# A change to a kernel

A Trainium2 kernel in raw Bass. Each change is traced through the code before it is run; then its result is given, and at the end why.

## The inputs

From the reference program:

~~~python
kernel_name = 'mk_gnn_ffn_d1_gnn_r8_90c850'
~~~

The reference program's inputs, by name, type and shape:

~~~text
x: float32 [1250, 768]
src: int32 [40000]
dst: int32 [40000]
L0_gnn_W1: float32 [768, 768]
L0_gnn_att_src1: float32 [768]
L0_gnn_att_dst1: float32 [768]
L0_gnn_b1: float32 [768]
L0_gnn_W2: float32 [768, 768]
L0_gnn_att_src2: float32 [768]
L0_gnn_att_dst2: float32 [768]
L0_gnn_b2: float32 [768]
L0_ffn_Wqk: float32 [768, 1536]
L0_ffn_bqk: float32 [1536]
L0_ffn_Wv: float32 [3, 768, 256]
L0_ffn_bv: float32 [3, 256]
L0_ffn_conv_w: float32 [256, 1, 3]
L0_ffn_conv_b: float32 [256]
L0_ffn_glob: float32 [4, 256]
L0_ffn_pos_bias: float32 [64, 64]
L0_ffn_Wg1: float32 [768, 32]
L0_ffn_bg1: float32 [32]
L0_ffn_Wg2: float32 [32, 3]
L0_ffn_bg2: float32 [3]
L0_ffn_Wp: float32 [768, 768]
L0_ffn_bp: float32 [768]
~~~

## The kernel

This version passes the check below. Parts that the changes do not touch are left out, as marked.

~~~python
import numpy as np
import concourse.bass as bass
from concourse import mybir
from contextlib import ExitStack
F32 = mybir.dt.float32
F32R = mybir.dt.float32r
BF16 = mybir.dt.bfloat16
FP16 = mybir.dt.float16
I32 = mybir.dt.int32
U16 = mybir.dt.uint16
BYTES = {F32: 4, F32R: 4, I32: 4, BF16: 2, FP16: 2, U16: 2}
ALU = mybir.AluOpType
ACT = mybir.ActivationFunctionType
AX = mybir.AxisListType
N = 1250
E = 40000
D = 768
HEADS = 3
HD = D // HEADS
GATE = 32
T = 125
NT = N // T
P = 128
KC = D // P
HALF = D // 2
HC = HD // P
G = 80
GE = E // G
ET = GE // T
W = 20
WP = (N + W - 1) // W
CTW = N + W
ACT_COLUMNS = 9
SHARES = 6
# ... lines 35 to 40 stand in the diff
NEG_SLOPE = 0.2
FAR = -1e30
ROUND = 12582912.0
WB = HD
WG = WB + GATE
BLOCKS = 3 * HEADS
SPAN = ((0, 418), (418, 416), (834, 416))
BANK = 512
SCALE = HD ** -0.5
TURNED_PARTS = (slice(0, 4), slice(4, NT))
Y_LOADS = (range(0, 1), range(1, 3), range(3, 8), range(8, 9), range(9, 10))
PARTS = ((1, 0), (0, 1), (0, 0))
HIGH_FIRST = ((0, 0), (0, 1), (1, 0))
class Own:
    def __init__(self, eng, sem):
        self.eng, self.sem, self.base, self.n = eng, sem, 0, 0
    def mark(self, ins):
        ins.then_inc(self.sem, 1)
        self.n += 1
    def wait(self):
        self.eng.wait_ge(self.sem, self.base + self.n)
    def done(self, ins):
        self.mark(ins)
        self.wait()
    def enter(self, i, steps):
        kept = (self.base, self.n, steps)
        self.base, self.n = self.base + self.n + i * steps, 0
        return kept
    def leave(self, kept, times):
        base, n, steps = kept
        assert self.n == steps, (self.n, steps)
        self.base, self.n = base, n + times * steps
def program(nc, x, src, dst, gnn, ffn, out):
    ctx = ExitStack()
    with ctx:
# ... lines 76 to 94 left out
        small = sb("small", [P, 8], F32, after("stat"))
        flag = sb("flag", [1, 1], I32, after("small"))
# ... lines 97 to 115 left out
        oh_src = sb("oh_src", [T, RING, ET, OHS], BF16, after("minus_half"))
        oh_win = sb("oh_win", [T, RING, ET, NT * W], BF16, after("oh_src"))
        countsT = sb("countsT", [T, NT, CTW], U16, after("oh_win"))
        iota = sb("iota", [T, NT * W], FP16, after("countsT"))
        bases = sb("bases", [1, G], I32, after("iota"))
# ... lines 121 to 124 left out
        tab_low = sb("tab_low", [T, G, ET, 2], FP16, after("Wraw"))
        tab_win = sb("tab_win", [T, G, ET, 2], FP16, after("tab_low"))
        tab_dst = sb("tab_dst", [T, ET, G], F32, after("tab_win"))
        tab_high = sb("tab_high", [T, ET, G], F32, after("tab_dst"))
        e0 = tensors["H_hi"][0]
        dst_i = sb("dst_i", [G, GE], I32, e0)
        src_i = sb("src_i", [G, GE], I32, e0 + 4096)
        dst_f = sb("dst_f", [G, GE], F32, e0 + 2 * 4096)
        src_high = sb("src_high", [G, GE], F32, e0 + 3 * 4096)
        src_low = sb("src_low", [G, GE], F32, e0 + 4 * 4096)
        rel = sb("rel", [G, GE], F32, e0 + 5 * 4096)
        win = sb("win", [G, GE], F32, e0 + 6 * 4096)
        iota_i = sb("iota_i", [T, NT * W], I32, e0 + 7 * 4096)
        attb = sb("attb", [P, 2, D], F32, e0 + 8 * 4096)
        junk_w = sb("junk_w", [P, D], F32, e0 + 10 * 4096)
        tab_rel = sb("tab_rel", [T, ET, G], F32, tensors["h_raw"][0])
        tab_ok = sb("tab_ok", [T, ET, G], F32, after("tab_rel"))
        tab_to = sb("tab_to", [T, ET, G], F32, tensors["xt_raw"][0])
# ... lines 143 to 208 left out
        PS = ctx.enter_context(nc.psum_tensor("PS", [P, 8, 512], F32))
        def blocks(bank, n):
            return PS[:, bank:bank + (n + 3) // 4, :].rearrange("p b (q c) -> p (b q) c", c=P)[:, 0:n, :]
        def bank(b, rows, cols):
            return PS[0:rows, b, 0:cols]
# ... lines 214 to 228 left out
        onehots_ready, group_counted, window_free = (sem(s) for s in
            ("onehots_ready", "group_counted", "window_free"))
        countsT_filled, countsT_ready = sem("countsT_filled"), sem("countsT_ready")
# ... lines 232 to 239 left out
        LAYER = [{name: sem(f"{name}_{l}") for name in (
            "bias_in", "slope_ready", "asb_turned", "asb_ready", "line_ready", "arg_ready", "exp_ready",
            "probs_ready", "probs_turned", "pt_hi", "pt_lo", "rows_done", "rows_out", "rows_turned",
            "xt_hi", "xt_lo", "msgs_done", "msgs_out")} for l in range(2)]
# ... lines 244 to 270 left out
        def act_first_line(l):
            nc.scalar.wait_ge(LAYER[l]["asb_ready"], 1)
            nc.scalar.wait_ge(LAYER[l]["slope_ready"], 1)
            act_slope_line(l, 0)
        def act_slope_line(l, d):
            L = LAYER[l]
            nc.scalar.activation(prob[:, :], asb[:, :, :].rearrange("p a b -> p (a b)"), ACT.Identity,
                                 bias=ad_slope[:, bass.ds(d, 1)], scale=NEG_SLOPE).then_inc(L["line_ready"], 1)
        def act_exp_edges(l, d):
            L = LAYER[l]
            nc.scalar.wait_ge(L["arg_ready"], d + 1)
            nc.scalar.activation(prob[:, :], prob[:, :], ACT.Exp).then_inc(L["exp_ready"], 1)
        def act_line(l, d):
            nc.scalar.wait_ge(LAYER[l]["probs_turned"], 2 * d)
            act_slope_line(l, d)
            act_exp_edges(l, d)
        def act_probs_high(l, d):
            L = LAYER[l]
            for h, part in enumerate(TURNED_PARTS):
                nc.scalar.wait_ge(L["probs_turned"], 2 * d + 1 + h)
                nc.scalar.activation(PT[0][:, part, :], blocks(0, NT)[0:T, part, 0:T], ACT.Copy).then_inc(L["pt_hi"], 1)
        def act_rows_high(l, d):
            L = LAYER[l]
            if l == 0:
                nc.scalar.wait_ge(L["rows_turned"], d + 1)
                nc.scalar.activation(XT[0][:, :, :], blocks(0, KC)[:, :, 0:T], ACT.Relu).then_inc(L["xt_hi"], 1)
            else:
                nc.scalar.wait_ge(L["rows_turned"], d + 1)
                nc.scalar.activation(xnT[0][:, :, bass.ds(d * T, T)], blocks(row_bank(l, d), KC)[:, :, 0:T], ACT.Copy).then_inc(L["xt_hi"], 1)
        def act_normalise(d):
            nc.scalar.wait_ge(ln_ready, d + 1)
            nc.scalar.activation(xn2[:, :], rows[:, :], ACT.Identity, bias=ln2[:, 3:4], scale=ln2[:, 2:3]).then_inc(xn2_ready, 1)
        def act_messages_next(l, d):
            L = LAYER[l]
            if l == 0:
                nc.scalar.wait_ge(L["msgs_done"], d + 1)
                to = h_next[:, bass.ds(d, 1), :].rearrange("p a d -> p (a d)")
                nc.scalar.activation(to[:, 0:HALF], bank(5, T, HALF), ACT.Copy)
                nc.scalar.activation(to[:, HALF:D], bank(6, T, HALF), ACT.Copy)
                nc.scalar.activation(asd[:, bass.ds(d, 1), :].rearrange("p a b -> p (a b)"), PS[0:T, 6, HALF:HALF + 2], ACT.Copy).then_inc(L["msgs_out"], 1)
        def act_split(s):
            nc.scalar.wait_ge(LAYER[0]["msgs_out"], s + 2)
            nc.scalar.activation(H[0][:, s, :], h_next[:, s, :], ACT.Copy).then_inc(split_hi, 1)
        def act_attention(l):
            L = LAYER[l]
            act = nc.scalar
            if l == 1:
                act_terms(l)
# ... lines 319 to 329 stand in the diff
                act_rows_high(l, 0)
                with act.Fori(1, NT - 2) as d:
                    act_probs_high(l, d + 1)
                    act_line(l, d + 2)
                    act_messages_next(l, d - 1)
                    act_rows_high(l, d)
                act_probs_high(l, NT - 1)
                for d in (NT - 2, NT - 1):
                    act_messages_next(l, d - 1)
                    act_rows_high(l, d)
                act.wait_ge(L["rows_done"], 2 * NT)
                for s in range(NT - 1):
                    act_split(s)
                act_messages_next(l, NT - 1)
                act_split(NT - 1)
            else:
                act_normalise(0)
                act_weight(0)
                with act.Fori(1, NT - 2) as d:
                    act_probs_high(l, d + 1)
                    act_line(l, d + 2)
                    act_rows_high(l, d - 1)
                    act_normalise(d)
                act_probs_high(l, NT - 1)
                for d in (NT - 2, NT - 1):
                    act_rows_high(l, d - 1)
                    act_normalise(d)
        def counts_of(d):
            return counts[:, bass.ds(d, 1), :].rearrange("p a b -> p (a b)")
        def dve_args(l, d, own):
            L, dve, cnt = LAYER[l], nc.vector, counts_of(d)
            ad = asd[:, bass.ds(d, 1), 1:2].rearrange("p a b -> p (a b)")
            src = asb[:, :, :].rearrange("p a b -> p (a b)")
            own.done(dve.tensor_scalar(far[:, :], cnt, 0.0, FAR, ALU.is_equal, ALU.mult))
# ... lines 364 to 366 left out
            own.done(dve.tensor_tensor_reduce(out=junk[:, :], in0=src, in1=far[:, :], scale=1.0, scalar=-3e38, op0=ALU.add, op1=ALU.max, accum_out=stat[:, 0:1]))
            own.done(dve.tensor_scalar(stat[:, 1:2], stat[:, 0:1], ad, None, ALU.add))
            own.mark(dve.scalar_tensor_tensor(stat[:, 2:3], stat[:, 1:2], NEG_SLOPE, stat[:, 1:2], ALU.mult, ALU.max))
            dve.wait_ge(L["line_ready"], d + 1)
            own.done(dve.scalar_tensor_tensor(prob[:, :], src, ad, prob[:, :], ALU.add, ALU.max))
# ... lines 372 to 388 left out
        def dve_rows_out(l, d):
# ... lines 390 to 396 left out
            for h in range(2):
                part = slice(h * HALF, (h + 1) * HALF)
                dve.wait_ge(L["rows_done"], 2 * d + 1 + h)
                dve.scalar_tensor_tensor(rows[:, part], bank(3 + h, T, HALF), rden[:, bass.ds(d, 1)], other[:, part], ALU.mult, ALU.add).then_inc(L["rows_out"], 1)
        def dve_row_stats(d, own):
# ... lines 402 to 409 left out
            dve.tensor_scalar(ln2[:, 1:2], mv2[:, 1:2], LN_EPS, None, ALU.add).then_inc(var_ready, 1)
        STAT_STEPS = 3
        def dve_rows_low(l, d):
            L, dve = LAYER[l], nc.vector
            dve.wait_ge(L["xt_hi"], d + 1)
            src = blocks(row_bank(l, d), KC)[:, :, 0:T]
            if l == 0:
                dve.scalar_tensor_tensor(XT[1][:, :, :], src, 0.0, XT[0][:, :, :].bitcast(F32), ALU.max, ALU.subtract).then_inc(L["xt_lo"], 1)
            else:
                at = bass.ds(d * T, T)
                dve.tensor_tensor(xnT[1][:, :, at], src, xnT[0][:, :, at].bitcast(F32), ALU.subtract).then_inc(L["xt_lo"], 1)
        def dve_slope(l):
            nc.vector.tensor_scalar(ad_slope[:, :], asd[:, :, 1], NEG_SLOPE, None, ALU.mult).then_inc(LAYER[l]["slope_ready"], 1)
        def dve_attention(l, own):
# ... lines 424 to 431 left out
            if l == 0:
# ... lines 433 to 436 left out
                with dve.Fori(1, NT - 2) as d:
# ... lines 438 to 448 left out
            else:
# ... lines 450 to 452 left out
                with dve.Fori(1, NT - 2) as d:
# ... lines 454 to 472 left out
        def pe_attention(l):
# ... lines 474 to 477 left out
            def turn_probs(d):
                pe.wait_ge(L["probs_ready"], d + 1)
                if isinstance(d, int) and d == 0:
                    pe.wait_ge(L["asb_ready"], 1)
                if l == 0 and (not isinstance(d, int) or d >= 2):
                    pe.wait_ge(L["xt_lo"], d - 1)
                for s in range(NT):
                    last = pe.transpose(blocks(0, NT)[0:T, s, 0:T], prob[:, s * T:(s + 1) * T], ident[0:T, 0:T])
                    if s + 1 in (TURNED_PARTS[0].stop, NT):
                        last.then_inc(L["probs_turned"], 1)
            def mix(d):
                pe.wait_ge(L["pt_hi"], 2 * d + 1)
                for h in range(2):
                    if not isinstance(d, int) or d >= 1:
                        pe.wait_ge(L["rows_out"], 2 * d - 1 + h)
                    for n in range(3 * NT):
                        if h == 0 and n == TURNED_PARTS[1].start:
                            pe.wait_ge(L["pt_hi"], 2 * d + 2)
                        if h == 0 and n == 2 * NT:
                            pe.wait_ge(L["pt_lo"], d + 1)
                        (a, b), s = HIGH_FIRST[n // NT], n % NT
                        last = pe.matmul(bank(3 + h, T, HALF), PT[a][:, s, :], H[b][:, s, h * HALF:(h + 1) * HALF], start=(n == 0), stop=(n == 3 * NT - 1))
                    last.then_inc(L["rows_done"], 1)
            def turn_out(d, n):
                src = rows if l == 0 else xn2
                if l == 0:
                    pe.wait_ge(L["rows_out"], 2 * d + 2)
                    pe.wait_ge(L["pt_lo"], n)
                else:
                    pe.wait_ge(xn2_ready, d + 1)
                    if not isinstance(d, int) or d >= 1:
                        pe.wait_ge(L["xt_lo"], d)
                for k in range(KC):
                    last = pe.transpose(blocks(row_bank(l, d), KC)[:, k, 0:T], src[:, k * P:(k + 1) * P], ident[0:T, 0:T])
                last.then_inc(L["rows_turned"], 1)
            def next_messages(d):
# ... lines 514 to 524 stand in the diff
            if l == 1:
                pe.wait_ge(split_dve, NT // 2)
                pe.wait_ge(split_pool, NT // 2)
            mix(0)
            turn_probs(1)
            if l == 0:
                turn_out(0, 2)
                with pe.Fori(1, NT - 1) as d:
                    mix(d)
                    turn_probs(d + 1)
                    next_messages(d - 1)
                    turn_out(d, d + 2)
                mix(NT - 1)
                next_messages(NT - 2)
                turn_out(NT - 1, NT)
                next_messages(NT - 1)
            else:
                mix(1)
                turn_probs(2)
                turn_out(0, 0)
                with pe.Fori(2, NT - 1) as d:
                    mix(d)
                    turn_probs(d + 1)
                    turn_out(d - 1, 0)
                mix(NT - 1)
                turn_out(NT - 2, 0)
                pe_columns("q", 0, range(0, HC))
                turn_out(NT - 1, 0)
        order = []
        for e in range(HEADS):
            if e == 0:
                order += [("q", e, n) for n in range(HC * 3)]
            order += [("k", e, n) for n in range(HC * 3)] + [("v", e, 0)]
            for i in range(NT):
# ... lines 559 to 578 left out
        def pe_columns(kind, e, groups=range(HC * 3)):
            slot = "qk".index(kind)
            nc.tensor.wait_ge(ws_lo, 3 * e + slot + 1)
            for n in groups:
                b = pe_group((kind, e, n))
                c, start, size = column_group(n)
                for m in range(3 * KC):
                    (x_, y_), k = PARTS[m // KC], m % KC
                    last = nc.tensor.matmul(bank(b, P, size), Ws[x_][slot][:, k, c * P:(c + 1) * P], xnT[y_][:, k, start:start + size],
                                            start=(m == 0), stop=(m == 3 * KC - 1))
                last.then_inc(group_done, 1)
        def pe_values(e, i):
# ... lines 591 to 593 left out
            for m in range(3 * KC):
                (x_, y_), k = PARTS[m // KC], m % KC
                last = nc.tensor.matmul(bank(b, T, width), xnT[x_][:, k, i * T:(i + 1) * T], Ws[y_][2][:, k, 0:width], start=(m == 0), stop=(m == 3 * KC - 1))
            last.then_inc(group_done, 1)
        def pe_scores(e, i):
# ... lines 599 to 603 left out
            for j in range(0, width, BANK):
                size = min(BANK, width - j)
                for m in range(3 * HC):
                    (x_, y_), c = PARTS[m // HC], m % HC
                    last = nc.tensor.matmul(bank(j // BANK, T, size), qT[x_][:, c, i * T:(i + 1) * T], kT[y_][:, c, j:j + size], start=(m == 0), stop=(m == 3 * HC - 1))
# ... lines 609 to 617 left out
        def pe_weighted(e, i):
# ... lines 619 to 621 left out
            for m in range(3 * (i + 1)):
                (x_, y_), s = PARTS[m // (i + 1)], m % (i + 1)
                last = nc.tensor.matmul(bank(b, T, HD), pT[x_][:, s, :], vs[y_][:, s, :], start=(m == 0), stop=(m == 3 * (i + 1) - 1))
# ... lines 625 to 632 left out
        def pe_ffn(pe):
            pe_columns("q", 0, range(HC, 2 * HC))
            pe.wait_ge(LAYER[1]["xt_lo"], NT)
# ... lines 636 to 657 left out
        def act_column_group(kind, e, n):
# ... lines 659 to 662 left out
            nc.scalar.activation(to[:, c, start:start + size], bank(6 + u % 2, P, size), ACT.Identity, bias=bias_col(kind, e, c)).then_inc(group_hi, 1)
# ... lines 664 to 672 left out
        def act_values(e, i):
            u = USE["v", e, i]
            nc.scalar.wait_ge(group_done, u + 1)
            nc.scalar.activation(vs[0][:, i, :], bank(6 + u % 2, T, HD), ACT.Copy).then_inc(group_hi, 1)
# ... lines 677 to 724 left out
        def dve_column_group(kind, e, n):
# ... lines 726 to 729 left out
            nc.vector.scalar_tensor_tensor(to[1][:, c, start:start + size], bank(6 + u % 2, P, size), bias_col(kind, e, c),
                                           to[0][:, c, start:start + size].bitcast(F32), ALU.add, ALU.subtract).then_inc(group_free, 1)
# ... lines 732 to 734 left out
        def dve_first_queries(own):
# ... lines 736 to 738 left out
            def queries(groups):
                for n in groups:
# ... lines 741 to 743 left out
                    dve.tensor_scalar(q_raw[:, c, 1 + start:1 + start + size], bank(6 + u % 2, P, size), bias_col("q", 0, c), None, ALU.add).then_inc(group_free, 1)
# ... lines 745 to 749 left out
        def conv_tap(c, tap, own):
            dve, x_ = nc.vector, q_raw[:, c, tap:tap + N]
            if tap == 1:
                own.done(dve.tensor_scalar(pexp[:, :], x_, conv_wc[:, c, 1:2], conv_bc[:, c:c + 1], ALU.mult, ALU.add))
            elif tap == 0:
                own.done(dve.scalar_tensor_tensor(pexp[:, :], x_, conv_wc[:, c, 0:1], pexp[:, :], ALU.mult, ALU.add))
            else:
                dve.scalar_tensor_tensor(pexp[:, :], x_, conv_wc[:, c, 2:3], pexp[:, :], ALU.mult, ALU.add).then_inc(conv_ready, 1)
# ... lines 758 to 785 left out
        def dve_values(e, i):
            u = USE["v", e, i]
            nc.vector.wait_ge(group_hi, HIGH["v", e, i] + 1)
            if e == 0:
                nc.vector.tensor_tensor(gate_h[:, i, :], PS[0:T, 6 + u % 2, HD:WG], bg1_b[:, :], ALU.add)
            nc.vector.tensor_tensor(vs[1][:, i, :], bank(6 + u % 2, T, HD), vs[0][:, i, :].bitcast(F32), ALU.subtract).then_inc(group_free, 1)
        def dve_max(e, i, own):
# ... lines 793 to 795 left out
            own.done(dve.tensor_tensor(s[:, i * T:seen(i)], s[:, i * T:seen(i)], tri[:, :], ALU.add))
# ... lines 797 to 801 left out
        def dve_weighted(e, i, own):
# ... lines 803 to 807 left out
            dve.scalar_tensor_tensor(ys_out[:, m % 2, :], bank(6 + u % 2, T, HD), att_den[:, 2 + r:3 + r],
                                     bv_b[:, e * HD:(e + 1) * HD], ALU.mult, ALU.add).then_inc(group_free, 1)
# ... lines 810 to 814 left out
        def gate_over_sum(to, own):
            dve = nc.vector
            own.done(dve.tensor_tensor(gate_c[:, 0, :], gate_e[:, 0, :], gate_e[:, 1, :], ALU.add))
            own.done(dve.tensor_tensor(gate_c[:, 0, :], gate_c[:, 0, :], gate_e[:, 2, :], ALU.add))
            own.done(dve.reciprocal(gate_c[:, 0, :], gate_c[:, 0, :]))
            return dve.tensor_tensor(to[:, :, :], gate_e[:, :, :], gate_c[:, 0:1, :].to_broadcast([T, HEADS, NT]), ALU.mult)
        def gate_logits(own):
# ... lines 822 to 824 left out
            for e in range(HEADS):
                own.done(dve.tensor_tensor(gate_t[:, :, :], gate_h[:, :, :], wg2_b[:, :, e:e + 1].rearrange("p a b -> p b a").to_broadcast([T, NT, GATE]), ALU.mult))
                own.done(dve.tensor_reduce(gate_e[:, e, :], gate_t[:, :, :], AX.X, ALU.add))
                own.done(dve.tensor_scalar(gate_e[:, e, :], gate_e[:, e, :], bg2_b[:, e:e + 1], None, ALU.add))
            gate_less_max(own)
        def gate_kept(own):
# ... lines 831 to 835 left out
            for e, pair in enumerate(tests):
# ... lines 837 to 840 left out
                own.done(dve.tensor_scalar(gate_scale[:, e, :], gate_c[:, 3, :], -1.0, 1.0, ALU.mult, ALU.add))
# ... lines 842 to 888 left out
        def sp_ffn(sp):
            L = LAYER[1]
            sp.wait_ge(L["probs_ready"], NT)
            with nc.allow_non_contiguous_dma(reason="small tables, a column for each chunk"):
# ... lines 893 to 900 left out
        def _(sp):
            sp.dma_start(dst_i[:, :], dst.rearrange("(g e) -> g e", g=G)).then_inc(edges_in, 16)
            sp.dma_start(src_i[:, :], src.rearrange("(g e) -> g e", g=G)).then_inc(edges_in, 16)
            with nc.allow_non_contiguous_dma(reason="the first destination of each group"):
                sp.dma_start(bases[:, :], dst.rearrange("(o g e) -> o g e", g=G, o=1)[:, :, 0]).then_inc(bases_in, 16)
            xr = x.rearrange("(t p) d -> p t d", p=T)
            rows_in(sp, xall[:, 0:2, :], xr[:, 0:2, :], x_head_in)
            for c in range(KC):
                sp.dma_start(Wraw[:, c, 0:D], gnn[0]["W"][c * P:(c + 1) * P, :]).then_inc(w_in, 16)
            rows_in(sp, xall[:, 2:NT, :], xr[:, 2:NT, :], x_in)
            sp.wait_ge(xn_ready, NT)
            for c in range(KC):
                sp.dma_start(Wraw2[:, c, 0:D], gnn[1]["W"][c * P:(c + 1) * P, :]).then_inc(w2_in, 16)
# ... lines 914 to 990 left out
        def _(pool):
# ... lines 992 to 996 left out
            own.done(pool.iota(iota_i[:, :], pattern=[[1, NT * W]], base=0, channel_multiplier=0))
# ... lines 998 to 1016 left out
            def next_scale(i):
                at = bass.ds(i, 1)
                pool.wait_ge(squares_ready, i - 1)
                own.done(pool.tensor_tensor(varep[:, at], sums[:, at], eps[:, :], ALU.add))
                own.done(pool.tensor_tensor(rstd[:, at], varep[:, at], minus_half[:, 0:1], ALU.pow))
                pool.tensor_tensor(shift[:, at], negmean[:, at], rstd[:, at], ALU.mult).then_inc(rstd_ready, 1)
            turned_rows_low(pool, 1)
            next_scale(2)
            with pool.Fori(1, NT - 2) as i:
                kept = own.enter(i - 1, 2)
                turned_rows_low(pool, i + 1)
                messages_low(pool, i - 1, i)
                next_scale(i + 2)
                own.leave(kept, NT - 3)
            for i in (NT - 2, NT - 1):
                turned_rows_low(pool, i + 1)
                messages_low(pool, i - 1, i)
            messages_low(pool, NT - 1, NT)
            pool.wait_ge(w2_in, 16 * KC)
            pool.wait_ge(att2_in, 32)
            for n in range(ACT_COLUMNS):
                if n >= 2:
                    pool.wait_ge(att2_act, n - 1)
                pool.tensor_tensor(product[:, n % 2, :], Wraw2[:, n // 2, 0:D], attb2[:, n % 2, :], ALU.mult).then_inc(product_ready, 1)
            pool.wait_ge(w2_hi, 1)
            pool.tensor_tensor(Wg[1][:, :, :], Wraw2[:, :, :], Wg[0][:, :, :].bitcast(F32), ALU.subtract).then_inc(w2_lo, 1)
            for s in range(1, NT, 2):
                pool.wait_ge(split_hi, s + 1)
                pool.tensor_tensor(H[1][:, s, :], h_next[:, s, :], H[0][:, s, :].bitcast(F32), ALU.subtract).then_inc(split_pool, 1)
            L = LAYER[1]
            pool.wait_ge(split_dve, NT // 2)
            pool.wait_ge(split_pool, NT // 2)
            pool.memset(half2[:, :], -0.5).then_inc(half_ready, 1)
            pool.wait_ge(L["bias_in"], 16)
            pool.wait_ge(half_ready, 1)
            for d in range(NT):
                pool.wait_ge(x_again, 32 * (d + 1))
                pool.tensor_tensor(x_plus[:, :], x_plus[:, :], bias_b[:, :], ALU.add).then_inc(x_plus_ready, 1)
# ... lines 1055 to 1061 stand in the diff
            for i in range(NT):
                pool.wait_ge(x2_loaded[i // (NT - 1)], 32)
                pool.tensor_tensor(x2_rows(i), x2_rows(i), bp_b[:, :], ALU.add).then_inc(x2_plus, 1)
        def normalise(i):
            nc.scalar.wait_ge(rstd_ready, i if not isinstance(i, int) or i >= 2 else 1)
            nc.scalar.activation(xn[:, :], xall[:, bass.ds(i, 1), :].rearrange("p a d -> p (a d)"), ACT.Identity,
                                 bias=shift[:, bass.ds(i, 1)], scale=rstd[:, bass.ds(i, 1)]).then_inc(xn_ready, 1)
        def squares(i):
            at = bass.ds(i, 1)
            if not isinstance(i, int):
                nc.scalar.wait_ge(squares_ready, i - 2)
            nc.scalar.activation(junk_x[0:T, :], xall[:, at, :].rearrange("p a d -> p (a d)"), ACT.Square, bias=mean_root[:, at], scale=D ** -0.5,
                                 accum_out=sums[:, at]).then_inc(squares_ready, 1)
        def act_rows(i):
            peeled = isinstance(i, int)
            nc.scalar.wait_ge(xn_turned, i + 1)
            if not peeled or i >= 1:
                nc.scalar.wait_ge(h_done, 2 * i)
            nc.scalar.activation(XT[0][:, :, :], blocks(0, KC)[:, :, 0:T], ACT.Copy).then_inc(xt_hi_ready, 1)
            if not peeled or i >= 1:
                act_second_half(i - 1)
                nc.scalar.wait_ge(xt_lo_ready, i)
            nc.scalar.activation(xt_raw[:, :, :], blocks(0, KC)[:, :, 0:T], ACT.Copy).then_inc(xt_raw_ready, 1)
        def message_tile(i):
            return H[0][:, bass.ds(i, 1), :].rearrange("p a d -> p (a d)")
        def act_first_half(i):
            nc.scalar.wait_ge(h_done, 2 * i + 1)
            if not isinstance(i, int) or i >= 1:
                nc.scalar.wait_ge(h_lo_ready, i)
            nc.scalar.activation(h_raw[:, 0:HALF], bank(5, T, HALF), ACT.Copy)
            nc.scalar.activation(message_tile(i)[:, 0:HALF], bank(5, T, HALF), ACT.Copy).then_inc(h_free, 1)
        def act_second_half(i):
            nc.scalar.wait_ge(h_done, 2 * i + 2)
            nc.scalar.activation(h_raw[:, HALF:WX], bank(6, T, WX - HALF), ACT.Copy)
            nc.scalar.activation(message_tile(i)[:, HALF:D], bank(6, T, HALF), ACT.Copy).then_inc(h_hi_ready, 1)
            nc.scalar.activation(asd[:, bass.ds(i, 1), :].rearrange("p a b -> p (a b)"), PS[0:T, 6, HALF:HALF + 2], ACT.Copy).then_inc(h_free, 1)
        @block.scalar
        def _(act):
# ... lines 1100 to 1102 left out
            for b, t in ((0, tab_low), (1, tab_win)):
                for c in range(2):
                    act.activation(t[:, :, :, c].rearrange("p g t -> p t g"), bank(b, T, ET * G).rearrange("p (t g) -> p t g", t=ET), ACT.Copy)
            for b, t in ((2, tab_dst), (3, tab_high)):
                act.activation(t[:, :, :].rearrange("p a b -> p (a b)"), bank(b, T, ET * G), ACT.Copy)
            act.activation(flag[:, :], bank(4, 1, 1), ACT.Copy).then_inc(tables_ready, 1)
# ... lines 1109 to 1122 left out
            with act.Fori(1, NT - 2) as i:
# ... lines 1124 to 1128 left out
                act_rows(i)
                if i + 1 < NT:
                    normalise(i + 1)
                act_first_half(i)
            act_second_half(NT - 1)
            act.wait_ge(countsT_ready, 1)
            column = 0
            for d in range(NT):
                if d >= 2:
                    act.wait_ge(ct_turned, d - 1)
                act.activation(ct_f[:, d % 2, :, :], countsT[:, :, d * T:(d + 1) * T], ACT.Copy).then_inc(ct_conv, 1)
                if d == 0:
                    act_terms(0)
                    act_first_line(0)
                if d == 3:
                    act_exp_edges(0, 0)
                while column < min(ACT_COLUMNS, (d - 1) * ACT_COLUMNS // (NT - 2)):
                    act.wait_ge(product_ready, column + 1)
                    c, a = column // 2, column % 2
                    act.activation(product[:, a, :], product[:, a, :], ACT.Copy, accum_out=Wraw2[:, c, D + a:D + a + 1]).then_inc(att2_act, 1)
                    column += 1
            act_attention(0)
            act_attention(1)
            act_ffn(act)
            for i in range(1, NT):
                scale(i)
                last_high(i)
        def onehots(g, buf):
            for hot, n, tab in ((oh_src, OHS, tab_low), (oh_win, NT * W, tab_win)):
                last = nc.vector.tensor_tensor(hot[:, buf, :, :].rearrange("p t (n c) -> p t n c", c=2),
                                               iota[:, 0:n].rearrange("p (o n c) -> p o n c", o=1, c=2).to_broadcast([T, ET, n // 2, 2]),
                                               tab[:, bass.ds(g, 1), :, :].rearrange("p g t (o c) -> p (g t) o c", o=1).to_broadcast([T, ET, n // 2, 2]), ALU.is_equal)
            last.then_inc(onehots_ready, 1)
# ... lines 1162 to 1175 stand in the diff
            own.done(nc.vector.tensor_scalar(src_high[:, :], src_high[:, :], ROUND, ROUND, ALU.add, ALU.subtract))
            own.mark(nc.vector.scalar_tensor_tensor(src_low[:, :], src_high[:, :], -float(T), src_i[:, :], ALU.mult, ALU.add))
            own.done(nc.vector.tensor_scalar(rel[:, :], dst_f[:, :], dst_f[:, 0:1], None, ALU.subtract))
            own.mark(nc.vector.scalar_tensor_tensor(win[:, :], src_high[:, :], float(W), rel[:, :], ALU.mult, ALU.add))
            own.mark(nc.vector.tensor_reduce(small[0:G, 1:2], rel[:, :], AX.X, ALU.max))
            own.done(nc.vector.tensor_reduce(small[0:G, 2:3], rel[:, :], AX.X, ALU.min))
            own.done(nc.vector.tensor_scalar(small[0:G, 3:4], small[0:G, 1:2], float(W - 1), None, ALU.is_gt))
            nc.vector.scalar_tensor_tensor(small[0:G, 4:5], small[0:G, 2:3], 0.0, small[0:G, 3:4], ALU.is_lt, ALU.add).then_inc(edge_rows_ready, 1)
            dve.wait_ge(x_head_in, 32)
            for i in range(2):
                for h in range(2):
                    last = nc.vector.bn_stats(bn[:, i, h, :], xall[:, i, h * HALF:(h + 1) * HALF])
            own.done(last)
            for i in range(2):
                last = nc.vector.bn_aggr(mv[:, i, :], bn[:, i, :, :])
            own.done(last)
            own.mark(nc.vector.tensor_scalar(negmean[:, 0:2], mv[:, :, 0], -1.0, None, ALU.mult))
            nc.vector.tensor_scalar(varep[:, 0:2], mv[:, :, 1], LN_EPS, None, ALU.add).then_inc(stats_ready, 1)
            dve.wait_ge(w_in, 16 * KC)
            dve.wait_ge(att_in, 32)
            for c in range(KC):
                for a in range(2):
                    own.done(nc.vector.tensor_tensor_reduce(out=junk_w[:, :], in0=Wraw[:, c, 0:D], in1=attb[:, a, :], scale=1.0, scalar=0.0,
                                                            op0=ALU.mult, op1=ALU.add, accum_out=Wraw[:, c, D + a:D + a + 1]))
            nc.vector.memset(small[:, 5:6], 0.0).then_inc(att_cols_ready, 1)
            dve.wait_ge(consts_ready, 3)
            dve.wait_ge(countsT_filled, 1)
            dve.wait_ge(tables_ready, 1)
            dve.wait_ge(bases_in, 16)
            spread = dve.value_load(flag[0:1, 0:1], min_val=0, max_val=2 * G)
            with dve.If(spread == 0):
                def add_and_fill(i, b, fill=True):
                    q = i * PER_TILE + b
# ... lines 1209 to 1215 stand in the diff
                with dve.Fori(0, NT - 1) as i:
                    for b in range(PER_TILE):
                        add_and_fill(i, b)
                for b in range(PER_TILE):
                    add_and_fill(NT - 1, b, fill=b + LAG < PER_TILE)
            with dve.Else():
                own_counts = Own(dve, dve_counts)
                dve.wait_ge(h_lo_ready, NT)
                own_counts.mark(nc.vector.tensor_scalar(tab_rel[:, :, :], tab_dst[:, :, :], float(W), None, ALU.add))
                with dve.Fori(0, WP) as w:
                    own_counts.wait()
                    kept = own_counts.enter(w, 6)
                    own_counts.done(nc.vector.tensor_scalar(tab_rel[:, :, :], tab_rel[:, :, :], float(-W), None, ALU.add))
                    own_counts.done(nc.vector.tensor_scalar(tab_ok[:, :, :], tab_rel[:, :, :], float(W - 1), None, ALU.is_le))
                    own_counts.done(nc.vector.scalar_tensor_tensor(tab_ok[:, :, :], tab_rel[:, :, :], 0.0, tab_ok[:, :, :], ALU.is_ge, ALU.mult))
                    own_counts.done(nc.vector.scalar_tensor_tensor(tab_to[:, :, :], tab_high[:, :, :], float(W), tab_rel[:, :, :], ALU.mult, ALU.add))
                    own_counts.done(nc.vector.scalar_tensor_tensor(tab_to[:, :, :], tab_to[:, :, :], 1.0, tab_ok[:, :, :], ALU.add, ALU.mult))
# ... lines 1233 to 1245 stand in the diff
            def attention_column(n):
                c, a = n // 2, n % 2
                own.done(nc.vector.tensor_tensor_reduce(out=junk_x[:, :], in0=Wraw2[:, c, 0:D], in1=attb2[:, a, :], scale=1.0, scalar=0.0,
                                                        op0=ALU.mult, op1=ALU.add, accum_out=Wraw2[:, c, D + a:D + a + 1]))
            dve.memset(stat[:, 7:8], 0.0).then_inc(LAYER[0]["msgs_out"], 1)
            dve.wait_ge(h_free, 2 * NT + 2)
            dve_slope(0)
            put_counts(dve, 0)
            dve.wait_ge(counts_ready, 1)
            dve_args(0, 0, own)
            put_counts(dve, 1)
            put_counts(dve, 2)
            dve_numerators(0, 0, own)
            dve.wait_ge(w2_in, 16 * KC)
            dve.wait_ge(att2_in, 32)
            for d in range(3, NT):
                put_counts(dve, d)
                if d < 3 + 2 * KC - ACT_COLUMNS:
                    attention_column(ACT_COLUMNS + d - 3)
            dve.memset(stat[:, 6:7], 0.0).then_inc(att2_dve, 1)
            dve_attention(0, own)
            for s in range(0, NT, 2):
                dve.wait_ge(split_hi, s + 1)
                nc.vector.tensor_tensor(H[1][:, s, :], h_next[:, s, :], H[0][:, s, :].bitcast(F32), ALU.subtract).then_inc(split_dve, 1)
            dve_attention(1, own)
            dve_ffn(dve, own)
            for i in range(NT):
                if i + 1 < NT:
                    turned_low(i + 1)
                dve.wait_ge(proj_done, i + 1)
                dve.wait_ge(x2_plus, i + 1)
                if i >= 2:
                    dve.wait_ge(out_stored[i % 2], 32 * (i // 2))
                b = 4 + 2 * (i % 2)
                dve.tensor_tensor(out_sb[:, i % 2, :], PS[0:T, b:b + 2, :].rearrange("p b c -> p (b c)")[:, 0:D], x2_rows(i), ALU.add).then_inc(out_ready, 1)
        @block.tensor
        def _(pe):
            pe.wait_ge(consts_ready, 3)
            pe.wait_ge(edge_rows_ready, 1)
            for b, rows in enumerate((src_low, win, dst_f, src_high)):
                for t in range(ET):
                    nc.tensor.transpose(PS[0:T, b, t * G:(t + 1) * G], rows[:, t * T:(t + 1) * T], ident[0:G, 0:G])
            nc.tensor.matmul(bank(4, 1, 1), small[0:G, 4:5], ones[0:G, 0:1], start=True, stop=True).then_inc(edge_rows_turned, 1)
            def turn_rows(i):
                pe.wait_ge(xn_ready, i + 1)
                if not isinstance(i, int) or i >= 1:
                    pe.wait_ge(xt_raw_ready, i)
                for k in range(KC):
                    last = nc.tensor.transpose(blocks(0, KC)[:, k, 0:T], xn[:, k * P:(k + 1) * P], ident[0:T, 0:T])
                last.then_inc(xn_turned, 1)
            def messages(i, part=0, parts=1):
                todo = [(h, n) for h in range(2) for n in range(3 * KC)]
                size = len(todo) // parts
                for h, n in todo[part * size:(part + 1) * size]:
                    if (h, n) == (0, 0):
                        pe.wait_ge(w_lo_ready, 2)
                        pe.wait_ge(xt_hi_ready, i + 1)
                    if n == 0:
                        pe.wait_ge(h_free, 2 * i + 1 + h)
                    if (h, n) == (0, 2 * KC):
                        pe.wait_ge(xt_lo_ready, i + 1)
                    lo, hi = ((0, HALF), (HALF, WX))[h]
                    (a, b), k = HIGH_FIRST[n // KC], n % KC
                    last = nc.tensor.matmul(bank(5 + h, T, hi - lo), XT[a][:, k, :], Wg[b][:, k, lo:hi], start=(n == 0), stop=(n == 3 * KC - 1))
                    if n == 3 * KC - 1:
                        last.then_inc(h_done, 1)
            def count(q, buf):
# ... lines 1313 to 1319 stand in the diff
            with pe.If(spread == 0):
                def count_and_multiply(i, last=False):
                    for b in range(PER_TILE):
                        count(i * PER_TILE + b, b % RING)
                        if b == PER_TILE - 2 and not last:
                            turn_rows(i + 1)
                        if b >= PER_TILE - SHARES:
                            messages(i, b - (PER_TILE - SHARES), SHARES)
                turn_rows(0)
                with pe.Fori(0, NT - 1) as i:
                    count_and_multiply(i)
                count_and_multiply(NT - 1, last=True)
            with pe.Else():
                turn_rows(0)
                with pe.Fori(0, NT - 1) as i:
                    messages(i)
# ... lines 1336 to 1345 stand in the diff
                if d == 1:
                    pe.wait_ge(LAYER[0]["asb_ready"], 1)
                if d >= 2:
                    pe.wait_ge(counts_ready, d - 1)
                for s in range(NT):
                    last = nc.tensor.transpose(blocks(3 * (1 - d % 2), NT)[0:T, s, 0:T], ct_f[:, d % 2, s, :], ident[0:T, 0:T])
                last.then_inc(ct_turned, 1)
            pe.wait_ge(counts_ready, NT)
            pe_attention(0)
            pe_attention(1)
            pe_ffn(pe)
            def project(i):
                pe.wait_ge(yt_lo, i + 1)
                if i >= 2:
                    pe.wait_ge(out_ready, i - 1)
                b = 4 + 2 * (i % 2)
                to = PS[0:T, b:b + 2, :].rearrange("p b c -> p (b c)")
                for slot in range(3):
                    for m in range(3 * KC):
                        (x_, y_), k = PARTS[m // KC], m % KC
                        last = pe.matmul(to[:, slot * WB:(slot + 1) * WB], yT[x_][:, i % 2, k, :], Ws[y_][slot][:, k, 0:WB], start=(m == 0), stop=(m == 3 * KC - 1))
                last.then_inc(proj_done, 1)
            pe.wait_ge(ws_lo, BLOCKS + 3)
            pe.wait_ge(group_free, len(USE))
            for i in range(NT):
                if i + 1 < NT:
                    turn_last(i + 1)
                project(i)
_INS = ("x", "src", "dst", "L0_gnn_W1", "L0_gnn_att_src1", "L0_gnn_att_dst1", "L0_gnn_b1", "L0_gnn_W2", "L0_gnn_att_src2",
        "L0_gnn_att_dst2", "L0_gnn_b2", "L0_ffn_Wqk", "L0_ffn_bqk", "L0_ffn_Wv", "L0_ffn_bv", "L0_ffn_conv_w", "L0_ffn_conv_b",
        "L0_ffn_glob", "L0_ffn_pos_bias", "L0_ffn_Wg1", "L0_ffn_bg1", "L0_ffn_Wg2", "L0_ffn_bg2", "L0_ffn_Wp", "L0_ffn_bp")
def kernel(**inputs):
    import numpy as _np
    import concourse.bacc as _bacc
# ... lines 1380 to 1388 left out
    gnn = [{"W": a[f"L0_gnn_W{l}"], "as": a[f"L0_gnn_att_src{l}"], "ad": a[f"L0_gnn_att_dst{l}"], "b": a[f"L0_gnn_b{l}"]} for l in (1, 2)]
# ... lines 1390 to 1392 left out
~~~

## The check

Each version is built for the chip and then run in the instruction-level simulator with its race detector on. The run must end, and the outputs must be finite and agree with the reference within bounds. A version can fail by a data race, a semaphore race, a deadlock, NaN or inf, wrong values, a read of memory that it has not written, or a refusal by the build. The simulator fills memory that was never written with NaN and refuses most reads of bytes that still belong to an earlier tile.

## Change 1, to the kernel above

~~~diff
--- before.py
+++ after.py
@@ -35,6 +35,7 @@
 PER_TILE = G // NT
 OHS = T + T % 2
 RING = 4
+WINDOW_BANKS = (2, 3, 4, 7)
 LAG = RING - 1
 WX = D + 2
 LN_EPS = 1e-5
@@ -319,11 +320,13 @@
                 act_first_line(l)
                 act_exp_edges(l, 0)
             act_probs_high(l, 0)
-            act_line(l, 1)
+            act.wait_ge(L["probs_turned"], 2)
+            act_slope_line(l, 1)
             if l == 0:
                 act.wait_ge(att2_act, ACT_COLUMNS)
                 act.wait_ge(att2_dve, 1)
                 act.activation(Wg[0][:, :, :], Wraw2[:, :, :], ACT.Copy).then_inc(w2_hi, 1)
+            act_exp_edges(l, 1)
             act_probs_high(l, 1)
             act_line(l, 2)
             if l == 0:
@@ -514,11 +517,13 @@
                 if l == 1:
                     return
                 pe.wait_ge(w2_lo, 1)
-                pe.wait_ge(L["xt_lo"], d + 1)
+                pe.wait_ge(L["xt_hi"], d + 1)
                 pe.wait_ge(L["msgs_out"], d + 1)
                 for h, (lo, hi) in enumerate(((0, HALF), (HALF, WX))):
                     for n in range(3 * KC):
-                        (a, b), k = PARTS[n // KC], n % KC
+                        if (h, n) == (0, 2 * KC):
+                            pe.wait_ge(L["xt_lo"], d + 1)
+                        (a, b), k = HIGH_FIRST[n // KC], n % KC
                         last = pe.matmul(bank(5 + h, T, hi - lo), XT[a][:, k, :], Wg[b][:, k, lo:hi], start=(n == 0), stop=(n == 3 * KC - 1))
                 last.then_inc(L["msgs_done"], 1)
             turn_probs(0)
@@ -1055,7 +1060,7 @@
                 pool.wait_ge(var_ready, d + 1)
                 own.done(pool.tensor_tensor(ln2[:, 2:3], ln2[:, 1:2], half2[:, :], ALU.pow))
                 pool.tensor_tensor(ln2[:, 3:4], ln2[:, 0:1], ln2[:, 2:3], ALU.mult).then_inc(ln_ready, 1)
-                if d == 0:
+                if d == NT // 2:
                     pool_weight(pool, 0)
             pool_ffn(pool)
             pool.wait_ge(bp_in, 16)
@@ -1162,14 +1167,14 @@
         def add_window(dve, q, buf, start):
             dve.wait_ge(group_counted, q + 1)
             cols = countsT[:, :, bass.ds(start, W)]
-            nc.vector.tensor_tensor(cols, bank(3 + buf % 2, T, NT * W).rearrange("p (a b) -> p a b", a=NT), cols, ALU.add).then_inc(window_free, 1)
+            nc.vector.tensor_tensor(cols, bank(WINDOW_BANKS[buf % RING], T, NT * W).rearrange("p (a b) -> p a b", a=NT), cols, ALU.add).then_inc(window_free, 1)
         def put_counts(dve, d):
             dve.wait_ge(ct_turned, d + 1)
             nc.vector.tensor_copy(counts[:, d, :].rearrange("p (a b) -> p a b", a=NT), blocks(3 * (1 - d % 2), NT)[0:T, :, 0:T]).then_inc(counts_ready, 1)
         @block.vector
         def _(dve):
             own = Own(dve, dve_own)
-            nc.vector.memset(small[:, 0:1], 0.0).then_inc(window_free, 2)
+            nc.vector.memset(small[:, 0:1], 0.0).then_inc(window_free, RING)
             dve.wait_ge(edges_in, 32)
             own.mark(nc.vector.tensor_copy(dst_f[:, :], dst_i[:, :]))
             own.done(nc.vector.tensor_scalar(src_high[:, :], src_i[:, :], -(T - 1) / 2, 1.0 / T, ALU.add, ALU.mult))
@@ -1209,7 +1214,7 @@
                     start = dve.value_load(bases[0:1, bass.ds(q, 1)], min_val=0, max_val=N - 1)
                     if fill:
                         onehots(q + LAG, (b + LAG) % RING)
-                    dve.wait_ge(window_free, q + 2)
+                    dve.wait_ge(window_free, q + RING)
                     add_window(dve, q, b, start)
                 for q in range(LAG):
                     onehots(q, q)
@@ -1233,13 +1238,13 @@
                     for c in range(2):
                         last = nc.vector.tensor_scalar(tab_win[:, :, :, c].rearrange("p g t -> p t g"), tab_to[:, :, :], -1.0, None, ALU.add)
                     own_counts.mark(last)
-                    with dve.Fori(0, G // 2) as j:
+                    with dve.Fori(0, G // RING) as j:
                         own_counts.wait()
-                        for b in range(2):
-                            onehots(j * 2 + b, b)
-                        for b in range(2):
-                            q = w * G + j * 2 + b
-                            dve.wait_ge(window_free, q + 2)
+                        for b in range(RING):
+                            onehots(j * RING + b, b)
+                        for b in range(RING):
+                            q = w * G + j * RING + b
+                            dve.wait_ge(window_free, q + RING)
                             add_window(dve, q, b, w * W)
                     own_counts.leave(kept, WP)
             nc.vector.memset(small[:, 0:1], 0.0).then_inc(countsT_ready, 1)
@@ -1313,7 +1318,7 @@
                 pe.wait_ge(onehots_ready, q + 1)
                 pe.wait_ge(window_free, q + 1)
                 for t in range(ET):
-                    last = nc.tensor.matmul(bank(3 + buf % 2, T, NT * W), oh_src[:, buf, t, 0:T], oh_win[:, buf, t, :], start=(t == 0), stop=(t == ET - 1))
+                    last = nc.tensor.matmul(bank(WINDOW_BANKS[buf % RING], T, NT * W), oh_src[:, buf, t, 0:T], oh_win[:, buf, t, :], start=(t == 0), stop=(t == ET - 1))
                 last.then_inc(group_counted, 1)
             pe.wait_ge(tables_ready, 1)
             spread = pe.value_load(flag[0:1, 0:1], min_val=0, max_val=2 * G)
@@ -1336,10 +1341,11 @@
                     turn_rows(i + 1)
                 messages(NT - 1)
                 with pe.Fori(0, WP) as w:
-                    with pe.Fori(0, G // 2) as j:
-                        for b in range(2):
-                            count(w * G + j * 2 + b, b)
+                    with pe.Fori(0, G // RING) as j:
+                        for b in range(RING):
+                            count(w * G + j * RING + b, b)
             pe.wait_ge(h_free, 2 * NT + 2)
+            pe.wait_ge(countsT_ready, 1)
             pe_terms(0)
             for d in range(NT):
                 pe.wait_ge(ct_conv, d + 1)
~~~

### Trace

**Step 1. Hunks in order.**
- Constants: adds `WINDOW_BANKS = (2, 3, 4, 7)`.
- `act_attention`: splits `act_line(l, 1)`, so the `Wg[0]` copy (layer 0) sits between the slope line and the exponential. Touches `prob`, `Wg[0]`, `line_ready`, `arg_ready`, `w2_hi`.
- - `next_messages`: the second wait becomes `xt_hi`; the `xt_lo` wait moves to (h, n) = (0, 12); the order becomes `HIGH_FIRST`. Touches `XT`, `Wg`, banks 5 and 6.
- Pool: `pool_weight(pool, 0)` moves from d = 0 to d = 5.
- `add_window`: reads a bank of four instead of `3 + buf % 2`.
- `window_free` starts at 4 instead of 2.
- DVE main branch waits for `q + RING`.
- DVE Else branch: 20 trips of 4 instead of 40 of 2.
- `count`: writes the bank of four.
- PE Else branch: 20 trips of 4, then a new PE wait on `countsT_ready` ahead of `pe_terms(0)`.

**Step 2. Split of the slope line and the exponential.** The ACT order for layer 0 is now: `probs_turned` >= 2, slope line 1 into `prob` (`line_ready` 2), wait `att2_act` 9 and `att2_dve` 1, copy to `Wg[0]`, then `arg_ready` >= 2 and the exponential. Can the copy wait for something that the exponential must release? `att2_act` is incremented by ACT itself in the column loop. At d = 9 the limit is min(9, 8*9//8) = 9, so all nine are issued before `act_attention(0)`. `att2_dve` comes from the DVE memset placed before `dve_attention(0, own)`. Neither needs exponential 1.

DVE needs `line_ready` >= 2 before it combines into `prob`, and ACT overwrites `prob` only after `arg_ready`. The copy touches neither `prob` nor `asb`. For layer 1 the three calls equal the old `act_line`. The old PE readers of `Wg[0]` are the first-phase messages, which finished before `h_free` reached its final count. The hunk holds.

**Step 3. `next_messages`.** `HIGH_FIRST` is (0,0), (0,1), (1,0). For n = 0..11 the stationary operand is `XT[0]`, for n = 12..17 it is `XT[1]`. The same three products are summed as under `PARTS`. Is `XT[1]` read before DVE writes it? At (0, 12) stands `pe.wait_ge(L["xt_lo"], d + 1)`, and h = 1 follows it in PE order. `XT[0]` is covered by `xt_hi` >= d + 1.

Did the earlier `xt_lo` wait protect PSUM banks 0 and 1, which DVE reads for the low half? Loop trip d = 1: `turn_probs(2)` waits `xt_lo` >= 1, then `next_messages(0)` wants `xt_hi` 1 and `xt_lo` 1, then `turn_out(1, 3)` writes banks 0 and 1. Trip 5: `turn_probs(6)` waits `xt_lo` >= 5 before its transposes. Tail: `next_messages(8)` waits `xt_hi` 9 and, inside, `xt_lo` 9; only afterwards does `turn_out(9, 10)` write banks 0 and 1. `next_messages(9)` then wants 10 and 10. Its own output goes to banks 5 and 6, guarded by `msgs_out` >= d + 1: one from the memset plus d from ACT.

ACT refills `XT[0]` after `rows_turned` d + 1, whose transposes are behind the matmuls of `next_messages(d - 1)`. The tensor engine page states that matmuls complete in program order. No hole.

**Step 4. Pool weight later.** At d = 5 Pool has passed `var_ready` 6 and issued the `ln_ready` product. Who needs `ws_lo` sooner? PE's first printed wait on it is in `pe_columns("q", 0, range(0, HC))`, after `turn_out(8, 0)`. That needs `xn2_ready` 9, hence `ln_ready` 9, which Pool supplies after d = 5 as long as `pool_weight` itself finishes. Its high half comes from `act_weight(0)`, issued before ACT's layer-1 loop. No printed wait forms a cycle. The bodies of `pool_weight` and the SP code that fills `x_again` are left out, so whether a later weight load stands ahead of the `x_again` loads is not visible. A later write to the low weights cannot meet an earlier reader that was previously safe. The number of `own` marks is unchanged.

**Step 5. Four window banks, main branch.** `PER_TILE` = 80/10 = 8, a multiple of `RING` = 4, so b % 4 = q % 4. PE `count(q)` waits `window_free` >= q + 1.
- q = 0..3: the initial 4 suffices; banks 2, 3, 4, 7.
- q = 4, bank 2: needs 5, so `add_window(0)` is complete.
- q = 41, bank 3: needs 42 = 4 + 38 adds, so the add for q = 37 is complete, same bank.
- q = 79, bank 7: needs 80, so the add for q = 75 is complete.

DVE before `add_window(q)` waits q + 4: exactly 4 plus q adds. That orders the overlapping read-modify-write of `countsT`. At q = 0 this is the memset's own 4. At q = 79 it is 83. It is reachable and strict. Keeping q + 2 would have been too weak, but the line did change.

The one-hot ring: `onehots(q + 3)` writes slot (q - 1) % 4 after `add_window(q - 1)` waited `group_counted` >= q, so count q - 1 has ended. PE may run three groups ahead and needs `onehots_ready` for each; that frees nothing early.

**Step 6. Do banks 2 and 7 collide with others?** In this phase `turn_rows` uses `blocks(0, 6)`, banks 0 and 1. Messages use 5 and 6. ACT reads 0, 1, 5 and 6. The start-up transposes used 0..3 and the flag used 4; ACT read them before `tables_ready`, which PE waits for ahead of any count. No printed early use of bank 7 exists. One window is 200 fp32, 800 bytes, within a bank. Each group starts its own bank, so the has-written clearing of `start` disturbs no open group. The DVE operand pair is one PSUM input and one SBUF input, legal as before.

**Step 7. After the windows.** Could `pe_terms(0)` or the count transposes reach bank 2 or 7 while DVE still reads them? PE now waits `countsT_ready` >= 1, set by a DVE memset behind the last add. Transposes for d = 0 use banks 3..5, for d = 1 banks 0..2, both after it. Does this wait close a circle? DVE needs only counts that PE already issued; nothing DVE awaits before the memset is in `pe_terms`. `pe_terms` is left out, but the wait precedes all of it.

**Step 8. Else branch.** G // RING = 20 exactly; q = w*80 + 4j + b, so q % 4 = b on both engines. DVE writes four slots; the previous trip's four adds had waited for their `group_counted`. Trip w = 62, j = 19, b = 3: q = 5039, DVE waits 5043 = 4 + 5039 adds. The step count for `enter(w, 6)` stays at five done plus one mark. The branches agree.

**Step 9. Weighing.** No printed line yields a race, cycle or wrong sum. The riskiest new access is the use of banks 2 and 7 as windows, closed by `pe.wait_ge(tables_ready, 1)` before, `window_free` during and `pe.wait_ge(countsT_ready, 1)` after. The remaining doubt is the hidden part of the Pool and SP code around the moved `pool_weight`. The forecast is that the version passes.

Verdict before the run: it passes the check (chance of passing: 88 in 100).

### Result

The version passed the check.

## Why change 1 passed

A near version failed with a data race:

~~~text
PsumBankConflict: PSUM bank conflict (core 0): PE WRITE(PS) and the earlier DVE READ(PS) both use PSUM bank 2, partitions 0-31, and nothing orders them: the earlier instruction is DVE instruction #281 and engine PE is only synchronized with DVE instructions through #280.
Prior Instruction I-1866 : DVE TensorTensor out=[dt.uint16@countsT_79_set:R[DVE_tmp_1869][[12700, 125], [1270, 10], [1, 20]]] in=[dt.float32@PS_set+1024:[[4096, 125], [1, 200]], dt.uint16@countsT_79_set:R[DVE_tmp_1869][[12700, 125], [1270, 10], [1, 20]]] op=AluOpType.add  update:S[window_free]++1
[cut]
~~~

From that version to this one:

~~~diff
--- before.py
+++ after.py
@@ -1346,4 +1346,5 @@
                             count(w * G + j * RING + b, b)
             pe.wait_ge(h_free, 2 * NT + 2)
+            pe.wait_ge(countsT_ready, 1)
             pe_terms(0)
             for d in range(NT):
~~~

The weakest place is the hand-over from the window counts to `pe_terms(0)`. `WINDOW_BANKS` puts windows in banks 2 and 7. PE's last `window_free` wait in the main branch is for 80, which covers the adds only through q = 75. The adds for q = 76 to 79 are still open, and q = 76 sits in bank 2. `pe.wait_ge(h_free, 2 * NT + 2)` orders ACT's drains of banks 5 and 6, not these adds.

The line that holds it is `pe.wait_ge(countsT_ready, 1)`. Its increment is on a DVE memset issued after the last add.

The near version lacks only that line. Its message names a DVE read at `PS_set+1024` (1024 / 512 = bank 2) that updates `window_free`, and PE synchronised only through #280 when #281 is the read. The PE writer is not named. It is likely in `pe_terms(0)`, because the later transposes wait for `ct_conv`, which ACT raises after its own `countsT_ready` wait. That the read is the add for q = 76 is likely too.

Before the change the windows lay in banks 3 and 4, and their first printed later writer, the d = 0 transpose, stood behind that `ct_conv` wait.

The rule comes from the message and the PSUM page: two engines on one bank and quadrant must be ordered.

On a chip. No chip run of this version is shown, and a pass in the simulator leaves that open.

The trace in hindsight. The forecast was right. Step 7 decided it: it asked whether `pe_terms(0)` or the transposes could reach bank 2 or 7 while DVE still reads, and closed it with the `countsT_ready` wait. Step 5's counts recompute: q = 79 needs 80 = 4 + 76, and DVE waits 83 = 4 + 79. Step 8's 5039 and 5043 hold as well.



Step 4 rested on left-out lines, the bodies of `pool_weight` and SP's loads, and its claims about `own` marks and low-weight readers were assumed. The run settles in the simulator that the move makes no deadlock or race there. Step 7 did not see the banks of `pe_terms`; the near run shows that a PE write to bank 2 needed the wait.

To carry over. When a PSUM ring is widened into new banks, check the first later access of each new bank by every engine other than the reader against the last ring reads, because the producer's waits to reuse a slot leave the final RING reads unordered with the producer.
